# A change to a kernel

A Trainium2 kernel in raw Bass. Each change is traced through the code before it is run; then its result is given, and at the end why.

## The inputs

From the reference program:

~~~python
kernel_name = 'mk_adaln_ffn_d2_seqx_r8_21e392'
~~~

The reference program's inputs, by name, type and shape:

~~~text
x: float32 [128, 32, 512]
cond_128: float32 [128, 128]
fside_S_0: float32 [32]
L0_cond_weight: float32 [32, 8, 9]
L0_cond_c_weight: float32 [32, 128]
L0_ffn_W_base: float32 [512, 512]
L0_ffn_b_base: float32 [512]
L0_ffn_W_router: float32 [8, 512]
L0_ffn_A: float32 [8, 16, 512]
L0_ffn_B: float32 [8, 512, 16]
L1_cond_W0: float32 [128, 128]
L1_cond_b0: float32 [128]
L1_cond_W1: float32 [128, 128]
L1_cond_b1: float32 [128]
L1_cond_W2: float32 [128, 8]
L1_cond_b2: float32 [8]
L1_cond_weight: float32 [8, 32, 32, 1]
L1_cond_bias_k: float32 [8, 32]
L1_ffn_W_base: float32 [512, 512]
L1_ffn_b_base: float32 [512]
L1_ffn_W_router: float32 [8, 512]
L1_ffn_A: float32 [8, 16, 512]
L1_ffn_B: float32 [8, 512, 16]
~~~

## The kernel

This version passes the check below.

~~~python
import numpy as np
import concourse.bass as bass
from concourse import mybir
from contextlib import ExitStack
F32 = mybir.dt.float32
F32R = mybir.dt.float32r
U32 = mybir.dt.uint32
ALU = mybir.AluOpType
ACT = mybir.ActivationFunctionType
AX = mybir.AxisListType
P = 128
N, C, D = 128, 32, 512
SPT = P // C
TILES = N // SPT
TAPS, GROUPS = 9, 4
PH = 16
NB = D // PH
CG = C // GROUPS
REACH = PH // 2
WINDOWS = PH // REACH
XWIN = GROUPS * WINDOWS
QUART = 4
KT = D // P
assert NB * SPT == P and CG * PH == P and PH == QUART * KT
E, R = 8, 16
ER = E * R
AR = ER + E
SCALING = 2.0
LORA = SCALING / 2
ATT = 2 * N + 2 * E
FIRST_KS, LAST_KS = slice(0, 2), slice(2, 4)
HI, LO = 0, 1
DH = D // 2
OUT = slice(AR, AR + DH)
SPLITS = [(HI, HI), (HI, LO), (LO, HI)]
LAST = TILES - 1
LOOP_FROM = 3
UNROLL = 4
ROUNDS = (TILES - 2 - LOOP_FROM) // UNROLL
BATCH_AT = LOOP_FROM - 1
assert TILES % UNROLL == 0 and BATCH_AT + 2 == UNROLL
LINKS = [4, 5]
IOTA = slice(AR + DH, AR + DH + 2 * E)
EQUAL = slice(IOTA.stop, IOTA.stop + 2 * E)
WEIGHED = slice(EQUAL.stop, EQUAL.stop + 2 * E)
PACK = {"condT": N, "cw": C, "side": GROUPS, "W0": P, "W1": P, "W2": E, "b0": 1, "b1": 1,
        "b2": E, "ident": P, "iota": E, "own": SPT * E}
FIRST_PACK = N + C + GROUPS
def build(nc, d):
    ctx = ExitStack()
    with ctx:
        def sb(name, shape, dt=F32):
            return ctx.enter_context(nc.sbuf_tensor(name, shape, dt))
        def bank(name):
            return ctx.enter_context(nc.psum_tensor(name, [P, 512], F32))
        def sem(name):
            return ctx.enter_context(nc.semaphore(name))
        conv_w = sb("conv_w", [P, GROUPS, P // 2])
        wa_raw = [sb(f"wa_raw{y}", [P, KT, AR + DH]) for y in range(2)]
        wb_raw = [sb(f"wb_raw{y}", [P, KT, DH]) for y in range(2)]
        lb_raw = [sb(f"lb_raw{y}", [P, D]) for y in range(2)]
        wa = [sb(f"wa{y}", [P, 2, KT, AR + DH], F32R) for y in range(2)]
        wb = [sb(f"wb{y}", [P, 2, KT, DH], F32R) for y in range(2)]
        lb_w = [sb(f"lb_w{y}", [P, 2, D], F32R) for y in range(2)]
        bias = [sb(f"bias{y}", [P, D]) for y in range(2)]
        pack = sb("pack", [P, sum(PACK.values())])
        at = dict(zip(PACK, np.cumsum([0, *PACK.values()])))
        condT, cw_sb, side_sb, w0_sb, w1_sb, w2_sb, b0_sb, b1_sb, b2_sb, ident, iota, own = (
            pack[:, int(at[k]):int(at[k]) + n] for k, n in PACK.items())
        cw_wide = sb("cw_wide", [P, GROUPS * P])
        conv_bias = sb("conv_bias", [P, TILES, SPT * GROUPS])
        hid = sb("hid", [P, 2, N])
        att_m = sb("att_m", [P, SPT, E])
        att_mT = sb("att_mT", [SPT * E, N])
        kern_sb = sb("kern_sb", [SPT * E, C * C])
        bk_sb = sb("bk_sb", [SPT * E, P])
        mix_nat = sb("mix_nat", [P, C * C])
        mix = sb("mix", [P, N, C])
        mix_bias = sb("mix_bias", [P, TILES])
        ones = sb("ones", [P, P])
        k_sums = sb("k_sums", [P, 2, AR + D])
        k_sum = sb("k_sum", [P, AR + D])
        column_sums = sb("column_sums", [P, AR + D])
        x_win = sb("x_win", [P, XWIN, UNROLL, P])
        x_tok = sb("x_tok", [P, D])
        xb = sb("xb", [P, D])
        y0 = sb("y0", [P, UNROLL, D])
        y_raw = [sb(f"y_raw{n}", [P, KT, P]) for n in range(UNROLL)]
        x1 = sb("x1", [P, D])
        passed = sb("passed", [P, D])
        base_bias = sb("base_bias", [P, D])
        x1b = sb("x1b", [P, D])
        x1b_last = sb("x1b_last", [P, D])
        zeros = sb("zeros", [P, D], F32R)
        yT = [[sb(f"yT{y}_{p}", [P, KT, P], F32R) for p in range(2)] for y in range(2)]
        res = sb("res", [P, D])
        res_last = sb("res_last", [P, D])
        top = [sb(f"top{y}", [P, 8]) for y in range(2)]
        top_i = [sb(f"top_i{y}", [P, 8], U32) for y in range(2)]
        half_top = [sb(f"half_top{y}", [P, 2]) for y in range(2)]
        wts = [sb(f"wts{y}", [P, 2]) for y in range(2)]
        gates = [sb(f"gates{y}", [P, E]) for y in range(2)]
        mark = sb("mark", [P, 1])
        hw = [sb(f"hw{y}", [P, ER]) for y in range(2)]
        hwT = [[sb(f"hwT{y}_{p}", [P, P], F32R) for p in range(2)] for y in range(2)]
        ps_conv = [bank(f"ps_conv{n}") for n in range(GROUPS)]
        ps_t0, ps_opening, ps_mix = ps_conv[1:]
        ps_out = [ctx.enter_context(nc.psum_tensor(f"ps_out{y}", [P, 2, 512], F32)) for y in range(2)]
        att = ps_opening[:, ATT:ATT + 4 * E].rearrange("p (a e) -> p a e", e=E)
        att_s = ps_opening[:, ATT + 4 * E:ATT + 4 * E + 4]
        ps_hwT = [ps_out[0][:, 1, 0:P], ps_out[1][:, 1, 0:P], ps_t0[:, 0:P]]
        l_wa, l_wb, l_lb, l_bias = ([sem(f"l_{n}{y}") for y in range(2)] for n in ("wa", "wb", "lb", "bias"))
        l_conv, l_pack, l_cond, l_kern = sem("l_conv"), sem("l_pack"), sem("l_cond"), sem("l_kern")
        x_opening = [sem(f"x_opening{t}") for t in range(2 * UNROLL)]
        x_loaded, tok_loaded, stored = sem("x_loaded"), sem("tok_loaded"), sem("stored")
        wa_hi, wa_lo, wb_hi, wb_lo, lb_hi, lb_lo = (
            [sem(f"{n}{y}") for y in range(2)] for n in ("wa_hi", "wa_lo", "wb_hi", "wb_lo", "lb_hi", "lb_lo"))
        zeros_ready, ones_ready = sem("zeros_ready"), sem("ones_ready")
        cw_ready, cb_mm, cb_ready = sem("cw_ready"), sem("cb_mm"), sem("cb_ready")
        mlp_mm, mlp_act, mlp_dve = sem("mlp_mm"), sem("mlp_act"), sem("mlp_dve")
        mixk_mm, mixb_ready, mix_zero = sem("mixk_mm"), sem("mixb_ready"), sem("mix_zero")
        k_summed, sums_mm, sums_ready = sem("k_summed"), sem("sums_mm"), sem("sums_ready")
        mix_nat_ready, mix_stored, mix_loaded = sem("mix_nat_ready"), sem("mix_stored"), sem("mix_loaded")
        mix_first = [sem("mix_first0"), sem("mix_first1")]
        names = ["xb", "conv", "y0", "yt", "x1", "x1b", "mix", "passed", "bb", "out"]
        s = {n: sem("s_" + n) for n in names}
        iota_ready = [sem("iota_ready0"), sem("iota_ready1")]
        for n in ["ar", "top", "half", "wts", "hw", "hwt", "hwh", "hwl", "yh", "yl", "base", "b", "route"]:
            s[n] = [sem(f"s_{n}{y}") for y in range(2)]
        last_half, bias_added = sem("last_half"), sem("bias_added")
        def need(eng, semaphore, value):
            if isinstance(value, int) and value <= 0:
                return
            eng.wait_ge(semaphore, value)
        def stages(eng, step):
            def at(t):
                step(t, t % UNROLL, lambda k: 0 <= t + k < TILES)
            for t in range(2, LOOP_FROM):
                at(t)
            with eng.Fori(0, ROUNDS) as i:
                t = i * UNROLL + LOOP_FROM
                for j in range(UNROLL):
                    step(t + j, (LOOP_FROM + j) % UNROLL, lambda k: True)
            for t in range(LOOP_FROM + ROUNDS * UNROLL, LAST):
                at(t)
        def turned(y, t):
            return ps_hwT[2] if isinstance(t, int) and t in (0, LAST) else ps_hwT[y]
        def out_banks(y, t):
            return ps_out[0] if isinstance(t, int) and t == LAST else ps_out[y]
        def features(y, t, part):
            return yT[0][part] if isinstance(t, int) and t == LAST else yT[y][part]
        def mixed():
            return ps_mix[:, :].rearrange("p (k t) -> p k t", t=P)
        def mixing(t):
            return mix[:, bass.ds(t * SPT, SPT), :].rearrange("p a b -> p (a b)")
        def mixing_half(q):
            return mix_nat[:, q * 512:(q + 1) * 512], (ps_mix[:, :], ps_out[1][:, 1, :])[q]
        block = ctx.enter_context(nc.Block())
        @block.sync
        def _(sp):
            def load_x(t, slot):
                sp.wait_ge(s["conv"], 2 * (t - slot))
                sp.dma_start(x_win[:, :, slot, :], d["x_win"][t]).then_inc(x_loaded, 16)
            def load_x_opening(t):
                need(sp, s["conv"], 2 * (t - UNROLL + 1))
                sp.dma_start(x_win[:, :, t % UNROLL, :], d["x_win"][t]).then_inc(x_opening[t], 16)
            def load_weights(y):
                sp.dma_start(wa_raw[y][:, :, :], d[f"wa{y}"]).then_inc(l_wa[y], 16)
                sp.dma_start(wb_raw[y][:, :, :], d[f"wb{y}"]).then_inc(l_wb[y], 16)
            def load_tok(t):
                need(sp, s["xb"], t)
                sp.dma_start(x_tok[:, :], d["x_tok"][t]).then_inc(tok_loaded, 16)
            sp.dma_start(pack[:, 0:FIRST_PACK], d["pack"][:, 0:FIRST_PACK]).then_inc(l_cond, 16)
            sp.dma_start(conv_w[:, :, :], d["conv_w"]).then_inc(l_conv, 16)
            load_x_opening(0)
            sp.dma_start(pack[:, FIRST_PACK:], d["pack"][:, FIRST_PACK:]).then_inc(l_pack, 16)
            sp.dma_start(wa_raw[0][:, :, :], d["wa0"]).then_inc(l_wa[0], 16)
            load_x_opening(1)
            sp.dma_start(kern_sb[:, :], d["kern"]).then_inc(l_kern, 16)
            sp.dma_start(bk_sb[:, :], d["bk"]).then_inc(l_kern, 16)
            sp.dma_start(lb_raw[0][:, :], d["lb0"]).then_inc(l_lb[0], 16)
            sp.dma_start(wb_raw[0][:, :, :], d["wb0"]).then_inc(l_wb[0], 16)
            load_tok(0)
            sp.dma_start(bias[0][:, :], d["bias0"]).then_inc(l_bias[0], 16)
            load_x_opening(2)
            sp.dma_start(wa_raw[1][:, :, :], d["wa1"]).then_inc(l_wa[1], 16)
            sp.dma_start(wb_raw[1][:, :, :], d["wb1"]).then_inc(l_wb[1], 16)
            load_x_opening(3)
            sp.wait_ge(mix_zero, 1)
            sp.wait_ge(mix_nat_ready, 2)
            def mix_rows(t):
                for j in range(SPT):
                    n = t * SPT + j
                    sp.dma_start(mix[j * C:(j + 1) * C, n, :],
                                 mix_nat[n:n + 1, :].rearrange("p (i o) -> p i o", o=C)).then_inc(mix_first[t], 16)
            mix_rows(0)
            sp.dma_start(d["scratch"], mix_nat[:, :]).then_inc(mix_stored, 16)
            sp.dma_start(bias[1][:, :], d["bias1"]).then_inc(l_bias[1], 16)
            load_tok(1)
            mix_rows(1)
            sp.dma_start(lb_raw[1][:, :], d["lb1"]).then_inc(l_lb[1], 16)
            for t in range(UNROLL, 2 * UNROLL):
                load_x_opening(t)
            def store(t, result=res):
                sp.wait_ge(s["out"], t + 1)
                sp.dma_start(d["out"][t], result[:, :]).then_inc(stored, 16)
            def step(t, slot, has):
                load_tok(t + 1)
                if has(-2):
                    store(t - 2)
                if slot == LOOP_FROM and has(6):
                    load_x(t + 5, 0)
                    load_x(t + 6, 1)
                elif slot in (0, 1) and has(6):
                    load_x(t + 6, slot + 2)
            load_tok(2)
            sp.wait_ge(mix_stored, 16)
            for j in range(SPT):
                sp.dma_start(mix[j * C:(j + 1) * C, 2 * SPT + j::SPT, :],
                             d["scratch"][2 * SPT + j::SPT, :].rearrange("t (i o) -> i t o", o=C)).then_inc(mix_loaded, 16)
            stages(sp, step)
            store(LAST - 2)
            store(LAST - 1)
            for half in range(2):
                sp.wait_ge(s["out"], LAST + 1 + half)
                sp.dma_start(d["out"][LAST][:, half * DH:(half + 1) * DH],
                             res_last[:, half * DH:(half + 1) * DH]).then_inc(stored, 16)
            sp.wait_ge(stored, 16 * (TILES + 1))
        @block.tensor
        def _(pe):
            mm = nc.tensor.matmul
            def window_rows(window):
                return slice(window * REACH * CG, (window + 1) * REACH * CG)
            def conv(t):
                if t == 0:
                    pe.wait_ge(l_conv, 16)
                need(pe, s["y0"], t)
                pe.wait_ge(x_opening[t], 16)
                for g in range(GROUPS):
                    for window in range(WINDOWS):
                        out = ps_conv[0][window_rows(window), :].rearrange("p (n g b) -> p n g b", g=GROUPS, b=NB)[:, :, g, :]
                        last = mm(out, conv_w[:, g, :],
                                  x_win[:, g * WINDOWS + window, t % UNROLL, :].rearrange("p (n b) -> p n b", b=NB),
                                  start=True, stop=True, skip_group_check=True)
                        if g == GROUPS - 1:
                            last.then_inc(s["conv"], 1)
            def conv_four(t):
                pe.wait_ge(s["y0"], t)
                if isinstance(t, int) and t == UNROLL:
                    pe.wait_ge(sums_ready, 2)
                    for x in x_opening[UNROLL:]:
                        pe.wait_ge(x, 16)
                else:
                    pe.wait_ge(x_loaded, 16 * (t - UNROLL))
                for g in range(GROUPS):
                    if g == GROUPS - 1:
                        pe.wait_ge(s["yl"][1], t - 2)
                    for window in range(WINDOWS):
                        mm(ps_conv[g][window_rows(window), :], conv_w[:, g, :],
                           x_win[:, g * WINDOWS + window, :, :].rearrange("p t x -> p (t x)"),
                           start=True, stop=True, skip_group_check=True).then_inc(s["conv"], 1)
            def first_product_0(ks):
                pe.wait_ge(l_wa[0], 16)
                pe.wait_ge(s["yt"], 1)
                for k in ks:
                    last = mm(ps_out[0][:, 0, 0:AR + DH], y_raw[0][:, k, :], wa_raw[0][:, k, :],
                              start=(k == 0), stop=(k == KT - 1), skip_group_check=True)
                if k == KT - 1:
                    last.then_inc(s["ar"][0], 1)
            def second_product_0(ks):
                pe.wait_ge(l_wb[0], 16)
                for k in ks:
                    last = mm(ps_out[0][:, 1, OUT], y_raw[0][:, k, :], wb_raw[0][:, k, :],
                              start=(k == 0), stop=False, skip_group_check=True)
                if k == KT - 1:
                    last.then_inc(s["base"][0], 1)
            def first_product(y, t, before_low=None):
                opens = isinstance(t, int) and t == 1 - y
                if opens:
                    pe.wait_ge(wa_hi[y], 2)
                    if y == 1:
                        pe.wait_ge(mix_nat_ready, 2)
                if not (y == 1 and isinstance(t, int) and t == LAST):
                    need(pe, s["x1"] if y == 0 else s["out"], t)
                pe.wait_ge(s["yh"][y], t + y)
                for n, (dp, wp) in enumerate(SPLITS):
                    if wp == LO and opens:
                        pe.wait_ge(wa_lo[y], 2)
                    if dp == LO:
                        if before_low:
                            before_low()
                        pe.wait_ge(s["yl"][y], t + y)
                    for k in range(KT):
                        last = mm(out_banks(y, t)[:, 0, 0:AR + DH], features(y, t, dp)[:, k, :], wa[y][:, wp, k, :],
                                  start=(n == 0 and k == 0), stop=(n == len(SPLITS) - 1 and k == KT - 1),
                                  skip_group_check=True)
                last.then_inc(s["ar"][y], 1)
            def second_product(y, t, before_low=None):
                if isinstance(t, int) and t == 1 - y:
                    pe.wait_ge(wb_hi[y], 1)
                    pe.wait_ge(wb_lo[y], 1)
                for n, (dp, wp) in enumerate(SPLITS):
                    if dp == LO and before_low:
                        before_low()
                    for k in range(KT):
                        last = mm(out_banks(y, t)[:, 1, OUT], features(y, t, dp)[:, k, :], wb[y][:, wp, k, :],
                                  start=(n == 0 and k == 0), stop=False, skip_group_check=True)
                last.then_inc(s["base"][y], 1)
            def turn_hw(y, t):
                pe.wait_ge(s["hw"][y], t + 1)
                if y == 1 and isinstance(t, int) and t == 0:
                    pe.wait_ge(sums_ready, 2)
                mm(turned(y, t), hw[y][:, :], ident, is_transpose=True,
                   start=isinstance(t, int) and t in (0, LAST), stop=True,
                   skip_group_check=True).then_inc(s["hwt"][y], 1)
            def b_product(y, t):
                if isinstance(t, int) and t == 0:
                    pe.wait_ge(lb_hi[y], 1)
                    pe.wait_ge(lb_lo[y], 1)
                pe.wait_ge(s["hwh"][y], t + 1)
                for half in range(2):
                    for n, (dp, wp) in enumerate(SPLITS):
                        if half == 0 and dp == LO:
                            pe.wait_ge(s["hwl"][y], t + 1)
                        last = mm(out_banks(y, t)[:, half, OUT], hwT[y][dp][:, :],
                                  lb_w[y][:, wp, half * DH:(half + 1) * DH],
                                  start=False, stop=(n == len(SPLITS) - 1), skip_group_check=True)
                    if half == 0 and y == 1 and isinstance(t, int) and t == LAST:
                        last.then_inc(last_half, 1)
                last.then_inc(s["b"][y], 1)
            def mix_product(t, after_conv=None):
                if after_conv is not None:
                    pe.wait_ge(s["y0"], after_conv)
                need(pe, s["yl"][1], t)
                pe.wait_ge(s["x1"], t + 1)
                if isinstance(t, int) and t < 2:
                    pe.wait_ge(mix_first[t], 16 * SPT)
                for k in range(KT):
                    last = mm(ps_mix[:, k * P:(k + 1) * P], x1[:, k * P:(k + 1) * P], mixing(t), start=True, stop=True)
                last.then_inc(s["mix"], 1)
            def keep_busy(count):
                pe.wait_ge(zeros_ready, 1)
                for _ in range(count):
                    mm(ps_out[0][:, 0, :], zeros[:, 0:P], zeros[:, :], start=True, stop=True)
            def biases_product(g):
                return mm(ps_t0[:, g * N:(g + 1) * N], cw_wide[:, g * P:(g + 1) * P], condT, start=True, stop=True)
            keep_busy(4)
            pe.wait_ge(l_cond, 16)
            pe.wait_ge(cw_ready, 1)
            for g in range(GROUPS):
                last = biases_product(g)
            last.then_inc(cb_mm, 1)
            def kernel_scores():
                pe.wait_ge(mlp_act, 2)
                mm(ps_opening[:, 2 * N:2 * N + E], hid[:, 1, :], w2_sb, start=True, stop=True).then_inc(mlp_mm, 1)
            def turn_probabilities():
                pe.wait_ge(mlp_dve, 9)
                nc.tensor.transpose(ps_opening[0:SPT * E, 0:N], att_m[:, :, :].rearrange("p a b -> p (a b)"),
                                    ident).then_inc(mlp_mm, 1)
            def mixing_biases():
                pe.wait_ge(mlp_dve, 10)
                pe.wait_ge(l_kern, 32)
                mm(ps_opening[:, N:2 * N], bk_sb[:, :], att_mT[:, :], start=True, stop=True).then_inc(mlp_mm, 1)
            def mixing_matrices(q):
                mm(mixing_half(q)[1], att_mT[:, :], kern_sb[:, q * 512:(q + 1) * 512],
                   start=True, stop=True).then_inc(mixk_mm, 1)
            def column_sums_product():
                pe.wait_ge(ones_ready, 1)
                pe.wait_ge(k_summed, 3)
                pe.wait_ge(mixb_ready, 1)
                mm(ps_t0[:, 0:AR + DH], ones[:, :], k_sum[:, 0:AR + DH], start=True, stop=True)
                mm(ps_opening[:, 0:DH], ones[:, :], k_sum[:, AR + DH:AR + D], start=True, stop=True).then_inc(sums_mm, 1)
            def step(t, slot, has):
                first_product(0, t)
                if has(-2):
                    turn_hw(1, t - 2)
                mix_product(t - 1, t + 5 if slot == LOOP_FROM and has(5) else None)
                if has(-2):
                    b_product(1, t - 2)
                second_product(0, t)
                if has(2) and slot == BATCH_AT:
                    conv_four(t + 2)
                first_product(1, t - 1, before_low=lambda: turn_hw(0, t))
                b_product(0, t)
                if isinstance(t, int) and t == 2:
                    pe.wait_ge(mix_loaded, 16 * SPT)
                second_product(1, t - 1)
            conv(0)
            pe.wait_ge(l_pack, 16)
            mm(ps_opening[:, 0:N], w0_sb, condT, start=True, stop=True).then_inc(mlp_mm, 1)
            keep_busy(2)
            pe.wait_ge(mlp_act, 1)
            mm(ps_opening[:, N:2 * N], w1_sb, hid[:, 0, :], start=True, stop=True).then_inc(mlp_mm, 1)
            keep_busy(1)
            first_product_0(range(0, 1))
            kernel_scores()
            first_product_0(range(1, KT))
            turn_probabilities()
            conv(1)
            mixing_biases()
            mixing_matrices(0)
            mixing_matrices(1)
            second_product_0(range(0, 2))
            pe.wait_ge(cb_ready, 1)
            turn_hw(0, 0)
            second_product_0(range(2, KT))
            b_product(0, 0)
            conv(2)
            first_product(0, 1)
            second_product(0, 1)
            mix_product(0)
            turn_hw(0, 1)
            conv(3)
            first_product(1, 0, before_low=column_sums_product)
            b_product(0, 1)
            second_product(1, 0)
            stages(pe, step)
            first_product(0, LAST)
            turn_hw(1, LAST - 2)
            mix_product(LAST - 1)
            b_product(1, LAST - 2)
            second_product(0, LAST, before_low=lambda: turn_hw(0, LAST))
            b_product(0, LAST)
            first_product(1, LAST - 1)
            mix_product(LAST)
            second_product(1, LAST - 1)
            first_product(1, LAST, before_low=lambda: turn_hw(1, LAST - 1))
            b_product(1, LAST - 1)
            second_product(1, LAST)
            turn_hw(1, LAST)
            b_product(1, LAST)
        @block.scalar
        def _(act):
            def copy(dst, src):
                return nc.scalar.activation(dst, src, ACT.Copy)
            def high_wa_part(y, ks):
                act.wait_ge(l_wa[y], 16)
                copy(wa[y][:, HI, ks, :], wa_raw[y][:, ks, :]).then_inc(wa_hi[y], 1)
            def high_wb(y):
                act.wait_ge(l_wb[y], 16)
                copy(wb[y][:, HI, :, :], wb_raw[y][:, :, :]).then_inc(wb_hi[y], 1)
            def high_lb(y):
                act.wait_ge(l_lb[y], 16)
                nc.scalar.activation(lb_w[y][:, HI, :], lb_raw[y][:, :], ACT.Copy, scale=LORA).then_inc(lb_hi[y], 1)
            def probabilities():
                act.wait_ge(mlp_dve, 3)
                nc.scalar.activation(att[:, 2, :], att[:, 1, :], ACT.Tanh).then_inc(mlp_act, 1)
            def weigh(y, t):
                act.wait_ge(s["top"][y], t + 1)
                nc.scalar.activation(half_top[y][:, :], top[y][:, 0:2], ACT.Copy, scale=0.5).then_inc(s["half"][y], 1)
                act.wait_ge(s["half"][y], t + 1)
                for k in range(2):
                    nc.scalar.activation(wts[y][:, k:k + 1], top[y][:, 1 - k:2 - k], ACT.Tanh, scale=-0.5,
                                         bias=half_top[y][:, k:k + 1]).then_inc(s["wts"][y], 1)
            def high_y(t, slot):
                act.wait_ge(s["yt"], t + 1)
                if not (isinstance(t, int) and t == 1):
                    act.wait_ge(s["base"][0], t)
                copy(yT[0][HI][:, :, :], y_raw[slot][:, :, :]).then_inc(s["yh"][0], 1)
            def save_sums():
                act.wait_ge(sums_mm, 1)
                copy(column_sums[:, 0:AR + DH], ps_t0[:, 0:AR + DH]).then_inc(sums_ready, 1)
                copy(column_sums[:, AR + DH:AR + D], ps_opening[:, 0:DH]).then_inc(sums_ready, 1)
            def pass_bias(t):
                if isinstance(t, int) and t == 0:
                    act.wait_ge(sums_ready, 2)
                    act.wait_ge(mixb_ready, 1)
                if isinstance(t, int) and t == 1:
                    act.wait_ge(s["x1b"], 1)
                else:
                    need(act, s["bb"], t)
                nc.scalar.activation(passed[:, :], column_sums[:, AR:AR + D], ACT.Copy,
                                     scale=mix_bias[:, bass.ds(t, 1)]).then_inc(s["passed"], 1)
            def turned_hw(y, t):
                act.wait_ge(s["hwt"][y], t + 1)
                need(act, s["b"][y], t)
                copy(hwT[y][HI][:, :], turned(y, t)).then_inc(s["hwh"][y], 1)
            def turned1(t):
                act.wait_ge(s["mix"], t + 1)
                if isinstance(t, int) and t == LAST:
                    act.wait_ge(s["base"][0], LAST + 1)
                else:
                    need(act, s["base"][1], t)
                copy(features(1, t, HI)[:, :, :], mixed()).then_inc(s["yh"][1], 1)
            def step(t, slot, has):
                if has(-2):
                    turned_hw(1, t - 2)
                weigh(0, t)
                turned1(t - 1)
                high_y(t + 1, (slot + 1) % UNROLL)
                turned_hw(0, t)
                weigh(1, t - 1)
                pass_bias(t)
            nc.scalar.preload_act_table(ACT.Gelu)
            act.wait_ge(l_cond, 16)
            copy(cw_wide[:, :].rearrange("p (g o c) -> p g o c", o=PH, c=CG),
                 cw_sb.rearrange("p (g c) -> p g c", c=CG).unsqueeze(2).to_broadcast([P, GROUPS, PH, CG])
                 ).then_inc(cw_ready, 1)
            act.wait_ge(l_pack, 16)
            act.wait_ge(mlp_mm, 1)
            nc.scalar.activation(hid[:, 0, :], ps_opening[:, 0:N], ACT.Gelu, bias=b0_sb).then_inc(mlp_act, 1)
            act.wait_ge(mlp_mm, 2)
            nc.scalar.activation(hid[:, 1, :], ps_opening[:, N:2 * N], ACT.Gelu, bias=b1_sb).then_inc(mlp_act, 1)
            probabilities()
            high_wa_part(0, FIRST_KS)
            high_wa_part(0, LAST_KS)
            weigh(0, 0)
            high_lb(0)
            high_wb(0)
            def mixing_copy(q):
                act.wait_ge(mixk_mm, q + 1)
                copy(*mixing_half(q)).then_inc(mix_nat_ready, 1)
            mixing_copy(0)
            mixing_copy(1)
            turned_hw(0, 0)
            high_y(1, 1)
            high_wa_part(1, FIRST_KS)
            high_wa_part(1, LAST_KS)
            high_wb(1)
            weigh(0, 1)
            turned1(0)
            turned_hw(0, 1)
            high_y(2, 2)
            save_sums()
            weigh(1, 0)
            pass_bias(0)
            high_lb(1)
            pass_bias(1)
            stages(act, step)
            turned_hw(1, LAST - 2)
            weigh(0, LAST)
            turned1(LAST - 1)
            turned_hw(0, LAST)
            pass_bias(LAST)
            weigh(1, LAST - 1)
            turned1(LAST)
            turned_hw(1, LAST - 1)
            weigh(1, LAST)
            turned_hw(1, LAST)
        @block.vector
        def _(dve):
            v = nc.vector
            def low(dst, src, hi):
                return v.tensor_tensor(dst, src, hi, ALU.subtract)
            def low_wa_part(y, ks, n):
                dve.wait_ge(wa_hi[y], n)
                low(wa[y][:, LO, ks, :], wa_raw[y][:, ks, :], wa[y][:, HI, ks, :].bitcast(F32)).then_inc(wa_lo[y], 1)
            def low_wb(y):
                dve.wait_ge(wb_hi[y], 1)
                low(wb[y][:, LO, :, :], wb_raw[y][:, :, :], wb[y][:, HI, :, :].bitcast(F32)).then_inc(wb_lo[y], 1)
            def low_lb(y):
                dve.wait_ge(lb_hi[y], 1)
                v.scalar_tensor_tensor(out=lb_w[y][:, LO, :], in0=lb_raw[y][:, :], scalar=LORA,
                                       in1=lb_w[y][:, HI, :].bitcast(F32), op0=ALU.mult,
                                       op1=ALU.subtract).then_inc(lb_lo[y], 1)
            v.memset(zeros[:, :].bitcast(F32), 0.0).then_inc(zeros_ready, 1)
            def biases():
                dve.wait_ge(l_cond, 16)
                dve.wait_ge(cb_mm, 1)
                v.tensor_tensor(conv_bias[:, :, :].rearrange("p t (n g) -> p g (t n)", g=GROUPS),
                                ps_t0[:, :].rearrange("p (g x) -> p g x", g=GROUPS),
                                side_sb.unsqueeze(2).to_broadcast([P, GROUPS, N]), ALU.add).then_inc(cb_ready, 1)
            def scores():
                dve.wait_ge(mlp_mm, 3)
                v.tensor_tensor(att[:, 0, :], ps_opening[:, 2 * N:2 * N + E], b2_sb, ALU.add).then_inc(mlp_dve, 1)
                dve.wait_ge(mlp_dve, 1)
                v.tensor_reduce(att_s[:, 0:1], att[:, 0, :], AX.X, ALU.max).then_inc(mlp_dve, 1)
                dve.wait_ge(mlp_dve, 2)
                v.tensor_scalar(att[:, 1, :], att[:, 0, :], att_s[:, 0:1], 0.5, ALU.subtract,
                                ALU.mult).then_inc(mlp_dve, 1)
            def probabilities():
                dve.wait_ge(mlp_act, 3)
                v.tensor_scalar(att[:, 1, :], att[:, 2, :], -1.0, 1.0, ALU.mult, ALU.add).then_inc(mlp_dve, 1)
                dve.wait_ge(mlp_dve, 4)
                v.reciprocal(att[:, 3, :], att[:, 1, :]).then_inc(mlp_dve, 1)
                dve.wait_ge(mlp_dve, 5)
                v.tensor_scalar(att[:, 0, :], att[:, 3, :], 2.0, -1.0, ALU.mult, ALU.add).then_inc(mlp_dve, 1)
                dve.wait_ge(mlp_dve, 6)
                v.tensor_reduce(att_s[:, 1:2], att[:, 0, :], AX.X, ALU.add).then_inc(mlp_dve, 1)
                dve.wait_ge(mlp_dve, 7)
                v.reciprocal(att_s[:, 2:3], att_s[:, 1:2]).then_inc(mlp_dve, 1)
                dve.wait_ge(mlp_dve, 8)
                v.scalar_tensor_tensor(out=att_m[:, :, :], in0=att[:, 0:1, :].to_broadcast([P, SPT, E]),
                                       scalar=att_s[:, 2:3], in1=own.rearrange("p (j e) -> p j e", e=E), op0=ALU.mult,
                                       op1=ALU.mult).then_inc(mlp_dve, 1)
            def turned_probabilities():
                dve.wait_ge(mlp_mm, 4)
                v.tensor_copy(att_mT[:, :], ps_opening[0:SPT * E, 0:N]).then_inc(mlp_dve, 1)
            def mixing_biases():
                dve.wait_ge(mlp_mm, 5)
                v.tensor_reduce(mix_bias[:, :], ps_opening[:, N:2 * N].rearrange("p (t j) -> p t j", j=SPT),
                                AX.X, ALU.add).then_inc(mixb_ready, 1)
            def pairs(y, t, columns):
                return out_banks(y, t)[:, 0, columns].rearrange("p (k e) -> p k e", e=E)
            def done(y, t, n):
                dve.wait_ge(s["route"][y], t * LINKS[y] + n)
            def held():
                v.memset(mark[:, :], 0.0)
            def add_mixing_bias(t, out, columns):
                return v.scalar_tensor_tensor(out=out[:, 0, columns], in0=column_sums[:, columns],
                                              scalar=mix_bias[:, bass.ds(t, 1)], in1=out[:, 0, columns],
                                              op0=ALU.mult, op1=ALU.add)
            def choose(y, t, between=None):
                def link(instruction):
                    instruction.then_inc(s["route"][y], 1)
                out = out_banks(y, t)
                logits = out[:, 0, ER:AR]
                if isinstance(t, int) and t == 0:
                    dve.wait_ge(s["ar"][y], 1)
                    if y == 1:
                        dve.wait_ge(sums_ready, 1)
                    v.tensor_copy(pairs(y, t, IOTA), iota.unsqueeze(1).to_broadcast([P, 2, E])).then_inc(iota_ready[y], 1)
                dve.wait_ge(s["ar"][y], t + 1)
                if y == 1:
                    columns = slice(ER, AR) if isinstance(t, int) and t == LAST else slice(0, AR)
                    link(add_mixing_bias(t, out, columns))
                    done(y, t, 1)
                held()
                v.max(top[y][:, :], logits).then_inc(s["top"][y], 1)
                if between:
                    between()
                dve.wait_ge(s["top"][y], t + 1)
                held()
                link(v.max_index(top_i[y][:, :], top[y][:, :], logits))
                done(y, t, y + 1)
                link(v.tensor_tensor(pairs(y, t, EQUAL), pairs(y, t, IOTA),
                                     top_i[y][:, 0:2].unsqueeze(2).to_broadcast([P, 2, E]), ALU.is_equal))
            def gate(y, t):
                def link(instruction):
                    instruction.then_inc(s["route"][y], 1)
                done(y, t, y + 2)
                dve.wait_ge(s["wts"][y], (t + 1) * 2)
                link(v.scalar_tensor_tensor(out=pairs(y, t, WEIGHED), in0=wts[y][:, :].unsqueeze(2).to_broadcast([P, 2, E]),
                                            scalar=1.0, in1=pairs(y, t, EQUAL), op0=ALU.add, op1=ALU.mult))
                done(y, t, y + 3)
                link(v.tensor_reduce(gates[y][:, :], pairs(y, t, WEIGHED).rearrange("p k e -> p e k"), AX.X, ALU.add))
                done(y, t, y + 4)
                v.tensor_tensor(hw[y][:, :].rearrange("p (e r) -> p e r", e=E),
                                out_banks(y, t)[:, 0, 0:ER].rearrange("p (e r) -> p e r", e=E),
                                gates[y][:, :].unsqueeze(2).to_broadcast([P, E, R]),
                                ALU.mult).then_inc(s["hw"][y], 1)
            def turned_hw(y, t):
                dve.wait_ge(s["hwh"][y], t + 1)
                low(hwT[y][LO][:, :], turned(y, t), hwT[y][HI][:, :].bitcast(F32)).then_inc(s["hwl"][y], 1)
            def halves(features):
                return features[:, :].rearrange("p (h d) -> p h d", h=2)
            def result(t, residual=x1b):
                dve.wait_ge(s["b"][1], t + 1)
                dve.wait_ge(s["x1b"], t + 1)
                need(dve, stored, t * 16)
                v.tensor_tensor(halves(res), ps_out[1][:, :, OUT], halves(residual), ALU.add).then_inc(s["out"], 1)
            def last_result():
                dve.wait_ge(s["x1b"], LAST + 1)
                for half in range(2):
                    if half == 0:
                        dve.wait_ge(last_half, 1)
                    else:
                        dve.wait_ge(s["b"][1], LAST + 1)
                    v.tensor_tensor(halves(res_last)[:, half, :], out_banks(1, LAST)[:, half, OUT],
                                    halves(base_bias)[:, half, :], ALU.add).then_inc(s["out"], 1)
            def middle(t):
                dve.wait_ge(s["b"][0], t + 1)
                dve.wait_ge(s["xb"], t + 1)
                need(dve, s["mix"], t)
                if isinstance(t, int) and t == 1:
                    dve.wait_ge(s["bb"], 1)
                else:
                    need(dve, s["x1b"], t)
                v.tensor_tensor(halves(x1), ps_out[0][:, :, OUT], halves(xb), ALU.add).then_inc(s["x1"], 1)
            def conv_sum(t, slots):
                the_bias = conv_bias[:, bass.ds(t, slots.stop - slots.start), :]
                return (y0[:, slots, :].rearrange("p t (n g b) -> p g t n b", g=GROUPS, b=NB),
                        the_bias.rearrange("p t (n g) -> p g t n", g=GROUPS).unsqueeze(4)
                        .to_broadcast([P, GROUPS, slots.stop - slots.start, SPT, NB]))
            def conv_one(t):
                dve.wait_ge(s["conv"], 2 * (t + 1))
                if t == 0:
                    dve.wait_ge(cb_ready, 1)
                y0_t, the_bias = conv_sum(t, slice(t, t + 1))
                v.tensor_tensor(y0_t[:, :, 0], ps_conv[0][:, :].rearrange("p (n g b) -> p g n b", g=GROUPS, b=NB),
                                the_bias[:, :, 0], ALU.add).then_inc(s["y0"], 1)
                turn_y(t, t)
            def conv_sums(t):
                need(dve, s["yt"], t)
                y0_t, the_bias = conv_sum(t, slice(0, UNROLL))
                for g in range(GROUPS):
                    dve.wait_ge(s["conv"], 2 * t + 2 * (g + 1))
                    v.tensor_tensor(y0_t[:, g], ps_conv[g][:, :].rearrange("p (t n b) -> p t n b", n=SPT, b=NB),
                                    the_bias[:, g], ALU.add).then_inc(s["y0"], 1)
            def turn_y(t, slot):
                dve.wait_ge(s["y0"], t + 1 if isinstance(t, int) and t < UNROLL else t - slot + UNROLL)
                need(dve, s["yl"][0], t - UNROLL)
                v.transpose(y_raw[slot][:, :, :].rearrange("p k (c o) -> p c k o", o=CG),
                            y0[:, slot, :].rearrange("p (c b) -> p c b", b=NB)).then_inc(s["yt"], 1)
            def turned1(t):
                dve.wait_ge(s["yh"][1], t + 1)
                low(features(1, t, LO)[:, :, :], mixed(), features(1, t, HI)[:, :, :].bitcast(F32)).then_inc(s["yl"][1], 1)
            def step(t, slot, has):
                choose(0, t)
                if has(-2):
                    turned_hw(1, t - 2)
                gate(0, t)
                if has(-2):
                    result(t - 2)
                turned1(t - 1)
                if has(2):
                    if slot == BATCH_AT:
                        conv_sums(t + 2)
                    turn_y(t + 2, (slot + 2) % UNROLL)
                turned_hw(0, t)
                choose(1, t - 1, between=lambda: middle(t))
                gate(1, t - 1)
            biases()
            conv_one(0)
            dve.wait_ge(l_pack, 16)
            scores()
            probabilities()
            turned_probabilities()
            choose(0, 0)
            gate(0, 0)
            conv_one(1)
            low_lb(0)
            turned_hw(0, 0)
            mixing_biases()
            low_wb(0)
            middle(0)
            conv_one(2)
            low_wa_part(1, FIRST_KS, 1)
            choose(0, 1)
            gate(0, 1)
            low_wa_part(1, LAST_KS, 2)
            turned1(0)
            turned_hw(0, 1)
            low_wb(1)
            choose(1, 0)
            middle(1)
            gate(1, 0)
            low_lb(1)
            conv_one(3)
            stages(dve, step)
            choose(0, LAST)
            turned_hw(1, LAST - 2)
            gate(0, LAST)
            turned1(LAST - 1)
            turned_hw(0, LAST)
            result(LAST - 2)
            middle(LAST)
            choose(1, LAST - 1)
            turned1(LAST)
            gate(1, LAST - 1)
            turned_hw(1, LAST - 1)
            choose(1, LAST)
            add_mixing_bias(LAST, out_banks(1, LAST), slice(0, ER)).then_inc(bias_added, 1)
            dve.wait_ge(bias_added, 1)
            gate(1, LAST)
            result(LAST - 1, x1b_last)
            turned_hw(1, LAST)
            last_result()
        @block.gpsimd
        def _(pool):
            g = nc.gpsimd
            def low_y(t, slot):
                pool.wait_ge(s["yh"][0], t)
                g.tensor_tensor(yT[0][LO][:, :, :], y_raw[slot][:, :, :], yT[0][HI][:, :, :].bitcast(F32),
                                ALU.subtract).then_inc(s["yl"][0], 1)
            def form_xb(t):
                pool.wait_ge(tok_loaded, 16 * (t + 1))
                need(pool, s["x1"], t)
                g.tensor_tensor(xb[:, :], x_tok[:, :], bias[0][:, :], ALU.add).then_inc(s["xb"], 1)
            def form_base_bias(t):
                pool.wait_ge(s["passed"], t + 1)
                need(pool, s["x1b"], t)
                g.tensor_tensor(base_bias[:, :], passed[:, :], bias[1][:, :], ALU.add).then_inc(s["bb"], 1)
            def form_x1b(t, dst=x1b):
                if dst is x1b:
                    need(pool, s["out"], t)
                pool.wait_ge(s["x1"], t + 1)
                pool.wait_ge(s["bb"], t + 1)
                g.tensor_tensor(dst[:, :], x1[:, :], base_bias[:, :], ALU.add).then_inc(s["x1b"], 1)
            def step(t, slot, has):
                form_base_bias(t - 1)
                form_xb(t)
                if isinstance(t, int) and t == 2:
                    form_x1b(t - 1)
                    low_y(t + 1, (slot + 1) % UNROLL)
                else:
                    low_y(t + 1, (slot + 1) % UNROLL)
                    form_x1b(t - 1)
            g.memset(mix[:, :, :], 0.0).then_inc(mix_zero, 1)
            g.memset(ones[:, :], 1.0).then_inc(ones_ready, 1)
            for n, ks in enumerate((FIRST_KS, LAST_KS)):
                pool.wait_ge(wa_hi[0], n + 1)
                g.tensor_tensor(wa[0][:, LO, ks, :], wa_raw[0][:, ks, :], wa[0][:, HI, ks, :].bitcast(F32),
                                ALU.subtract).then_inc(wa_lo[0], 1)
            pool.wait_ge(l_bias[0], 16)
            form_xb(0)
            low_y(1, 1)
            pool.wait_ge(l_wa[1], 16)
            g.tensor_tensor(k_sums[:, :, 0:AR + DH], wa_raw[1][:, 0:2, :], wa_raw[1][:, 2:4, :],
                            ALU.add).then_inc(k_summed, 1)
            pool.wait_ge(l_wb[1], 16)
            g.tensor_tensor(k_sums[:, :, AR + DH:AR + D], wb_raw[1][:, 0:2, :], wb_raw[1][:, 2:4, :],
                            ALU.add).then_inc(k_summed, 1)
            pool.wait_ge(k_summed, 2)
            g.tensor_tensor(k_sum[:, :], k_sums[:, 0, :], k_sums[:, 1, :], ALU.add).then_inc(k_summed, 1)
            form_xb(1)
            pool.wait_ge(l_bias[1], 16)
            pool.wait_ge(s["x1"], 1)
            g.tensor_tensor(base_bias[:, :], x1[:, :], bias[1][:, :], ALU.add).then_inc(s["bb"], 1)
            low_y(2, 2)
            pool.wait_ge(s["passed"], 1)
            pool.wait_ge(s["bb"], 1)
            g.tensor_tensor(x1b[:, :], base_bias[:, :], passed[:, :], ALU.add).then_inc(s["x1b"], 1)
            stages(pool, step)
            form_base_bias(LAST - 1)
            form_xb(LAST)
            form_x1b(LAST - 1, dst=x1b_last)
            form_base_bias(LAST)
            form_x1b(LAST, dst=base_bias)
def kernel(**inputs):
    import numpy as np
    import concourse.bacc as bacc
    from concourse.bass_utils import run_bass_kernel_spmd as run
    i = {k: np.asarray(v) for k, v in inputs.items()}
    x = i["x"]
    lead = TAPS // 2
    xp = np.zeros((TILES, SPT, GROUPS, CG, NB + 1, PH), x.dtype)
    xp.reshape(TILES, SPT, GROUPS, CG, (NB + 1) * PH)[..., lead:lead + D] = x.reshape(TILES, SPT, GROUPS, CG, D)
    windows = np.stack([xp.reshape(TILES, SPT, GROUPS, CG, -1)[..., n * REACH:n * REACH + D].reshape(
        TILES, SPT, GROUPS, CG, NB, PH) for n in range(WINDOWS)])
    x_win = windows.transpose(1, 6, 4, 3, 0, 2, 5).reshape(TILES, P, XWIN, P)
    w = i["L0_cond_weight"]
    conv_w = np.zeros((GROUPS, PH, CG, REACH, CG), w.dtype)
    for g in range(GROUPS):
        for k in range(TAPS):
            for po in range(REACH):
                conv_w[g, po + k, :, po, :] = w[g * CG:(g + 1) * CG, :, k].T
    wk = i["L1_cond_weight"][..., 0]
    kern = np.tile(wk.transpose(0, 2, 1).reshape(E, C * C), (SPT, 1))
    bk = np.zeros((SPT, E, SPT, C), wk.dtype)
    for j in range(SPT):
        bk[j, :, j, :] = i["L1_cond_bias_k"]
    def weights(layer, order):
        wb, a, r, b = (i[f"L{layer}_ffn_{n}"] for n in ("W_base", "A", "W_router", "B"))
        return {
            f"wa{layer}": order(np.concatenate([a.reshape(ER, D).T, r.T, wb.T[:, :DH]], axis=1)),
            f"wb{layer}": order(wb.T[:, DH:]),
            f"lb{layer}": b.transpose(0, 2, 1).reshape(ER, D),
            f"bias{layer}": np.tile(i[f"L{layer}_ffn_b_base"], (P, 1)),
        }
    f = np.float32
    pack = {
        "condT": i["cond_128"].T,
        "cw": i["L0_cond_c_weight"].T,
        "side": np.tile(i["fside_S_0"].reshape(GROUPS, CG).T, (PH, 1)),
        "W0": i["L1_cond_W0"], "W1": i["L1_cond_W1"], "W2": i["L1_cond_W2"],
        "b0": i["L1_cond_b0"][:, None], "b1": i["L1_cond_b1"][:, None],
        "b2": np.tile(i["L1_cond_b2"], (P, 1)),
        "ident": np.eye(P, dtype=f),
        "iota": np.tile(np.arange(E, dtype=f), (P, 1)),
        "own": np.repeat(np.tile(np.eye(SPT, dtype=f), (P // SPT, 1)), E, axis=1),
    }
    assert {k: a.shape[1] for k, a in pack.items()} == PACK
    arrays = {
        "x_win": x_win,
        "x_tok": x.reshape(TILES, P, D),
        "conv_w": conv_w.reshape(GROUPS, P, P // 2).transpose(1, 0, 2),
        **weights(0, lambda a: a.reshape(NB, QUART, KT, -1).transpose(1, 0, 2, 3).reshape(P, KT, -1)),
        **weights(1, lambda a: a.reshape(KT, P, -1).transpose(1, 0, 2)),
        "pack": np.concatenate(list(pack.values()), axis=1),
        "kern": kern, "bk": bk.reshape(SPT * E, P),
    }
    arrays = {k: np.ascontiguousarray(a) for k, a in arrays.items()}
    nc = bacc.Bacc("TRN2", target_bir_lowering=False, num_devices=1)
    d = {k: nc.dram_tensor(f"in_{k}", a.shape, F32, kind="ExternalInput").ap() for k, a in arrays.items()}
    d["out"] = nc.dram_tensor("out", (TILES, P, D), F32, kind="ExternalOutput").ap()
    d["scratch"] = nc.dram_tensor("scratch", (N, C * C), F32, kind="Internal").ap()
    build(nc, d)
    r = run(nc, [{f"in_{k}": a for k, a in arrays.items()}], core_ids=[0])
    return r.results[0]["out"].reshape(N, C, D)
~~~

## The check

Each version is built for the chip and then run in the instruction-level simulator with its race detector on. The run must end, and the outputs must be finite and agree with the reference within bounds. A version can fail by a data race, a semaphore race, a deadlock, NaN or inf, wrong values, a read of memory that it has not written, or a refusal by the build. The simulator fills memory that was never written with NaN and refuses most reads of bytes that still belong to an earlier tile.

## Change 1, to the kernel above

~~~diff
--- before.py
+++ after.py
@@ -143,8 +143,10 @@
                     step(t + j, (LOOP_FROM + j) % UNROLL, lambda k: True)
             for t in range(LOOP_FROM + ROUNDS * UNROLL, LAST):
                 at(t)
+        def apart(y, t):
+            return isinstance(t, int) and (t in (0, LAST) or (y, t) == (1, LAST - 1))
         def turned(y, t):
-            return ps_hwT[2] if isinstance(t, int) and t in (0, LAST) else ps_hwT[y]
+            return ps_hwT[2] if apart(y, t) else ps_hwT[y]
         def out_banks(y, t):
             return ps_out[0] if isinstance(t, int) and t == LAST else ps_out[y]
         def features(y, t, part):
@@ -295,23 +297,25 @@
                                   start=(n == 0 and k == 0), stop=(n == len(SPLITS) - 1 and k == KT - 1),
                                   skip_group_check=True)
                 last.then_inc(s["ar"][y], 1)
-            def second_product(y, t, before_low=None):
+            def second_product(y, t, before_low=None, splits=range(3)):
                 if isinstance(t, int) and t == 1 - y:
                     pe.wait_ge(wb_hi[y], 1)
                     pe.wait_ge(wb_lo[y], 1)
-                for n, (dp, wp) in enumerate(SPLITS):
+                for n in splits:
+                    dp, wp = SPLITS[n]
                     if dp == LO and before_low:
                         before_low()
                     for k in range(KT):
                         last = mm(out_banks(y, t)[:, 1, OUT], features(y, t, dp)[:, k, :], wb[y][:, wp, k, :],
                                   start=(n == 0 and k == 0), stop=False, skip_group_check=True)
-                last.then_inc(s["base"][y], 1)
+                if 2 in splits:
+                    last.then_inc(s["base"][y], 1)
             def turn_hw(y, t):
                 pe.wait_ge(s["hw"][y], t + 1)
                 if y == 1 and isinstance(t, int) and t == 0:
                     pe.wait_ge(sums_ready, 2)
                 mm(turned(y, t), hw[y][:, :], ident, is_transpose=True,
-                   start=isinstance(t, int) and t in (0, LAST), stop=True,
+                   start=apart(y, t), stop=True,
                    skip_group_check=True).then_inc(s["hwt"][y], 1)
             def b_product(y, t):
                 if isinstance(t, int) and t == 0:
@@ -395,12 +399,12 @@
             first_product_0(range(0, 1))
             kernel_scores()
             first_product_0(range(1, KT))
+            conv(1)
             turn_probabilities()
-            conv(1)
+            second_product_0(range(0, 2))
             mixing_biases()
             mixing_matrices(0)
             mixing_matrices(1)
-            second_product_0(range(0, 2))
             pe.wait_ge(cb_ready, 1)
             turn_hw(0, 0)
             second_product_0(range(2, KT))
@@ -409,8 +413,8 @@
             first_product(0, 1)
             second_product(0, 1)
             mix_product(0)
+            conv(3)
             turn_hw(0, 1)
-            conv(3)
             first_product(1, 0, before_low=column_sums_product)
             b_product(0, 1)
             second_product(1, 0)
@@ -423,8 +427,9 @@
             b_product(0, LAST)
             first_product(1, LAST - 1)
             mix_product(LAST)
-            second_product(1, LAST - 1)
+            second_product(1, LAST - 1, splits=range(0, 2))
             first_product(1, LAST, before_low=lambda: turn_hw(1, LAST - 1))
+            second_product(1, LAST - 1, splits=range(2, 3))
             b_product(1, LAST - 1)
             second_product(1, LAST)
             turn_hw(1, LAST)
@@ -705,6 +710,8 @@
                 turned1(t - 1)
                 if has(2):
                     if slot == BATCH_AT:
+                        if isinstance(t, int) and t == BATCH_AT:
+                            conv_one(t + 1)
                         conv_sums(t + 2)
                     turn_y(t + 2, (slot + 2) % UNROLL)
                 turned_hw(0, t)
@@ -715,8 +722,8 @@
             dve.wait_ge(l_pack, 16)
             scores()
             probabilities()
+            choose(0, 0)
             turned_probabilities()
-            choose(0, 0)
             gate(0, 0)
             conv_one(1)
             low_lb(0)
@@ -736,7 +743,6 @@
             middle(1)
             gate(1, 0)
             low_lb(1)
-            conv_one(3)
             stages(dve, step)
             choose(0, LAST)
             turned_hw(1, LAST - 2)
~~~

### Trace

1. The diff, in order.
- `apart(y, t)` is new: true for integer t of 0 or LAST, and for (1, LAST-1). `turned` uses it, so (1, 30) moves from `ps_out[1]` bank 1 to `ps_t0[:, 0:P]`.
- `second_product` gets `splits`; `s["base"]` is incremented only if 2 is in them.
- `turn_hw` takes `start=apart(y, t)`.
- PE opening: `conv(1)` moves before `turn_probabilities()`, and `second_product_0(range(0, 2))` before `mixing_biases()`.
- PE: `conv(3)` moves before `turn_hw(0, 1)`.
- PE tail: `second_product(1, LAST-1)` is split around `first_product(1, LAST, ...)`.
- DVE: `conv_one(3)` moves from the opening into step 2, before `conv_sums(4)`. `choose(0, 0)` moves before `turned_probabilities()`.

2. Constants: TILES=32, LAST=31, ROUNDS=27//4=6. Step t=2 is static, the loop covers 3..26, and 27..30 are static again. For a register t, `isinstance(t, int)` is false, so `apart` is False and both bank and `start` stay as before. Integer steps 27..30 call `turn_hw(1, t-2)` for 25..28, and (1,29) is explicit. Only (1,30) changes place.

3. Can the opening on PE deadlock? `conv(1)` waits y0>=1, given by `conv_one(0)`, which precedes `scores()` on DVE, and `x_opening[1]`, whose load has no blocking wait in front of it. `turn_probabilities` waits mlp_dve>=9, reached by DVE's `probabilities()`. That function needs mlp_mm 3 (`kernel_scores`, earlier on PE) and mlp_act 3 (Tanh, third on ACT). Next on DVE is `choose(0, 0)`, which waits ar[0]>=1 from `first_product_0(range(1, KT))`, also earlier on PE. Its further waits are on its own top and route. Then `turned_probabilities` waits mlp_mm>=4, which PE has issued without needing mlp_dve 10. `second_product_0(range(0, 2))` waits only l_wb[0], and SP reaches that load with no wait outstanding. `mixing_biases` then gets mlp_dve 10. The chain closes.

4. Do the moved opening pieces share a bank? `choose(0, 0)` reads and writes `ps_out[0][:, 0]`. PE meanwhile writes `ps_conv[0]`, `ps_opening` and `ps_out[0][:, 1, OUT]`, and with `mixing_matrices` also `ps_mix` and `ps_out[1]` bank 1. None is bank 0 of `ps_out[0]`. The group in `ps_out[0]` bank 1 opens at k=0 and resumes at k=2. Between these, `mixing_biases` clears `ps_opening`, the two matrices clear other banks, and `turn_hw(0, 0)` clears `ps_t0`. The partial sum keeps its bits.

5. ACT in the opening: `weigh(0, 0)` waits top[0]>=1, now given earlier. `mixing_copy(0)` waits mixk_mm 1, which needs l_kern and mlp_dve 10; DVE reaches that before `gate(0, 0)`, and `gate` needs only wts, from `weigh(0, 0)`, earlier on ACT. No cycle. `conv_one(1)` waits conv>=4, given by `conv(1)`.

6. `conv(3)` before `turn_hw(0, 1)`: it waits y0>=3, from `conv_one(2)`, which stands before `choose(0, 1)` on DVE and itself waits conv>=6 from `conv(2)`. It writes `ps_conv[0]` after that read. Bank 1 of `ps_out[0]`, where hw(0,1) is turned, is untouched.

7. The late `conv_one(3)`: can anything consume y_raw[3] or overwrite `ps_conv[0]` first? Its body waits conv>=8 and its add raises y0 to 4; `turn_y(3, 3)` waits y0>=4 and raises yt to 4. The next writer of `ps_conv[0]` is `conv_four(4)`, which has `pe.wait_ge(s["y0"], t)`, so y0>=4. conv counts: 8 before it, up to 16 after, and no increment of it comes before the wait for 8 is met. ACT's `high_y(3, 3)` waits yt>=4, and Pool's `low_y(3, 3)` waits yh[0]>=3. `conv_sums(4)` waits yt>=4 before rewriting all y0 slots. The bias slice is `ds(3, 1)`, as before.

8. Does that late y0 block PE in a ring? PE stops at `conv_four(4)` after `first_product(0, 2)`, `turn_hw(1, 0)`, `mix_product(1)`, `b_product(1, 0)` and `second_product(0, 2)`. DVE before `conv_one(3)` needs ar[0]>=3, hwh[1]>=1, wts[0]>=6, b[1]>=1, x1b>=1 and yh[1]>=2. The first, second and fourth come from those PE products with ACT's `turned_hw(1, 0)`. wts comes from ACT `weigh(0, 2)`. yh[1] comes from ACT `turned1(1)`, which needs mix>=2 and base[1]>=1. x1b comes from Pool's opening. ACT reaches `high_y(3)` only after `turned1(1)`. PE's products before the stop need only yh[0]>=2 and yl[0]>=2, plus earlier results such as x1>=2. SP's load 7 waits conv>=8, already given by `conv(3)`. PE's inner wait yl[1]>=2 is met by DVE `turned1(1)`, in front of `conv_one(3)`. No ring.

9. The guard `isinstance(t, int) and t == BATCH_AT` holds only at t=2. The loop's batch steps have a register t, and 30 fails `has(2)`. So `conv_one(3)` is emitted once.

10. Tail, `ps_t0` as target of (1,30). Its last conv use is `conv_four(28)` in step 26, consumed by `conv_sums(28)` long before. The previous turn there is (0,31). Its readers are ACT and DVE `turned_hw(0, LAST)`, and `b_product(0, LAST)` waits hwh[0]>=32 and hwl[0]>=32 before PE goes on. `turn_hw(1, 30)` follows. The next writer, `turn_hw(1, 31)`, comes after `b_product(1, LAST-1)`, which waits hwh[1]>=31 and hwl[1]>=31. ACT, DVE and PE all take the address from `turned(1, 30)` with an integer. `start=True` clears only that bank, where no sum is open.

11. Tail, the split sum. Splits 0,1 write `ps_out[1][:, 1, OUT]`, start at n=0,k=0. `first_product(1, LAST)` writes `ps_out[0]` bank 0, and the turn now goes to `ps_t0`. Split 2 is `(LO, HI)` with start False: bits still set, so it adds. It reads `yT[1][LO]`; tile 31 uses `yT[0]` through `features`, so no overwrite occurs. The late base[1] increment: waits on base[1] reach at most t=30 (`turned1(LAST-1)`), since `turned1(LAST)` waits base[0]>=32. No wait depends on the delayed 31.

12. Tail deadlock? `turn_hw(1, 30)` inside `first_product(1, 31)` waits hw[1]>=31 from `gate(1, LAST-1)`. DVE before it needs x1b>=31, b[1]>=30, b[0]>=32, ar[1]>=31 and yh[1]>=32; the last follows from mix>=32 by `mix_product(LAST)`, earlier on PE. wts comes from ACT `weigh(1, LAST-1)`, before ACT's `turned1(LAST)`. DVE's middle(31) reads `ps_out[0]` before x1>=32, on which `mix_product(LAST)` waits, so bank 0 is free for `first_product(1, 31)`. `choose(1, 31)` waits ar[1]>=32, issued without its help. `b_product(1, 30)` adds into `ps_out[1]` bank 0 only after hwh[1]>=31, after the gate read it.

13. Weighing: no ring, open sum or unordered bank was found. The riskiest new access is the turn of (1,30) into `ps_t0` shared with (0,31), closed by `pe.wait_ge(s["hwl"][y], t + 1)` in `b_product(0, LAST)`. The next is the delayed read of `ps_conv[0]`, closed by `pe.wait_ge(s["y0"], t)` in `conv_four`. A pass is forecast.

Verdict before the run: it passes the check (chance of passing: 93 in 100).

### Result

The version passed the check.

## Why change 1 passed

A near version failed with a data race:

~~~text
PsumBankConflict: PSUM bank conflict (core 0): Activation READ(ps_out1) and the earlier PE WRITE(ps_out1) both use PSUM bank 7, partitions 0-31, and nothing orders them: the earlier instruction is PE instruction #2179 and engine Activation is only synchronized with PE instructions through #2171.
Prior Instruction I-1319 :  PE Matmult out=[dt.float32@ps_out1_set+648:[[1024, 128], [1, 256]]] in=[dt.float32r@wb1_set+768:[[2048, 128], [1, 256]], dt.float32r@yT1_1_set+384:[[512, 128], [1, 128]]] start_tensor_calc=False stop_tensor_calc=False tile_size=(128, 128) tile_position=(0, 0)  update:S[s_base1]++1
[cut]
~~~

From that version to this one:

~~~diff
--- before.py
+++ after.py
@@ -144,6 +144,8 @@
             for t in range(LOOP_FROM + ROUNDS * UNROLL, LAST):
                 at(t)
+        def apart(y, t):
+            return isinstance(t, int) and (t in (0, LAST) or (y, t) == (1, LAST - 1))
         def turned(y, t):
-            return ps_hwT[2] if isinstance(t, int) and t in (0, LAST) else ps_hwT[y]
+            return ps_hwT[2] if apart(y, t) else ps_hwT[y]
         def out_banks(y, t):
             return ps_out[0] if isinstance(t, int) and t == LAST else ps_out[y]
@@ -314,5 +316,5 @@
                     pe.wait_ge(sums_ready, 2)
                 mm(turned(y, t), hw[y][:, :], ident, is_transpose=True,
-                   start=isinstance(t, int) and t in (0, LAST), stop=True,
+                   start=apart(y, t), stop=True,
                    skip_group_check=True).then_inc(s["hwt"][y], 1)
             def b_product(y, t):
~~~

The riskiest place is the tail. Split 2 of `second_product(1, LAST - 1)` is now issued after `turn_hw(1, LAST - 1)`. Before the change, that turn into `ps_out[1][:, 1, 0:P]` followed the whole product, and the next write to the bank, in `b_product`, waited on `s["hwh"]` and `s["hwl"]`.

With the split alone, four matmuls write `ps_out[1][:, 1, OUT]` after the turn, while `turned_hw` on ScalarE waits only for `s["hwt"]` and for `s["b"][1]` of the tile before, and neither orders its read against those matmuls. The near run reports this: a ScalarE read of `ps_out1` against PE #2179, a matmul from `wb1_set` and `yT1_1_set` that increments `s_base1`, with ScalarE synchronized only through #2171, likely the turn. The columns are disjoint, but the message and the skill's PSUM page judge by bank and partitions.

`return ps_hwT[2] if apart(y, t) else ps_hwT[y]` moves the (1, 30) turn to `ps_t0`, so its readers share no bank with split 2. `b_product(0, LAST)` has already waited for the readers of the (0, 31) turn there. `start=apart(y, t)` goes with it: the (0, 31) turn left bits set on those columns, and by the PSUM page a write without the flag would add (not run). In the old bank, `second_product`'s start had cleared them.

On a chip. No chip run of this version is shown, and a pass in the simulator leaves that open.

The trace in hindsight. The forecast was right. Steps 10 and 11 decided it: the turn of (1, 30) goes to `ps_t0`, whose earlier readers are waited for, and the split sum keeps its bits. The recounts hold: conv 8 then 16, y0 4, six loop rounds, base[1] waited to 30. The trace never asked what the split would do with the turn left in `ps_out[1]`; step 11 only says "the turn now goes to `ps_t0`", and step 13 ranks another access as riskiest. The result settles, for the simulator, the deadlock doubts of steps 3, 8 and 12 and the late `conv_one(3)` of step 7. No step rested on left-out lines.

To carry over. When part of a matmul group is moved past a transpose into the same PSUM bank, check whether the transpose's readers on other engines are ordered against the moved writes by bank, not by column; if the transpose is moved to another bank, check its `start` flag against the bits left there.
